# A change to a kernel

A Trainium2 kernel in Tile for eight cores. Each change is traced through the code before it is run; then its result is given, and at the end why.

## The inputs

From the reference program:

~~~python
kernel_name = 'mk_conv_seq_d2_conv_nchw64_9b43a4'
~~~

The reference program's inputs, by name, type and shape, before any split over the cores:

~~~text
x: bfloat16 [8, 64, 64, 64]
L0_conv_g_w: bfloat16 [32, 64]
L0_conv_g_b: bfloat16 [32]
L0_conv_theta_w: bfloat16 [32, 64]
L0_conv_theta_b: bfloat16 [32]
L0_conv_phi_w: bfloat16 [32, 64]
L0_conv_phi_b: bfloat16 [32]
L0_conv_W_w: bfloat16 [64, 32]
L0_conv_W_b: bfloat16 [64]
L0_conv_Wz1_w: bfloat16 [64, 32]
L0_conv_Wz1_b: bfloat16 [64]
L0_conv_mb: bfloat16 [32, 256]
L1_conv_weight: bfloat16 [64, 64]
~~~

## The kernel

This version passes the check below. Lines that stand in the diff are not repeated here, as marked.

~~~python
import concourse.bass as bass
import concourse.tile as tile
from concourse import mybir
from concourse.masks import make_identity
BF = mybir.dt.bfloat16
# ... lines 6 to 18 stand in the diff
def kernel(tc, ins, outs):
    nc = tc.nc
# ... lines 21 to 289 stand in the diff
        nc.tensor.matmul(pf[0:1, 0:1], gsum[:], onecol[:], start=True, stop=True)
        nc.vector.tensor_copy(fr[0:1, 0:1], pf[0:1, 0:1])
# ... lines 292 to 360 stand in the diff
~~~

## The check

Each version is built for the chip and then run in the instruction-level simulator with its race detector on. The run must end, and the outputs must be finite and agree with the reference within bounds. A version can fail by a data race, a semaphore race, a deadlock, NaN or inf, wrong values, a read of memory that it has not written, or a refusal by the build. The simulator fills memory that was never written with NaN and refuses most reads of bytes that still belong to an earlier tile. Tile gives a tile its slot at its first write; tiles of one tag take their slots in the order in which the code first writes them, while other ready work may be reordered; a deadlock over slots is found when the kernel is built.

## Change 1, to the kernel above

~~~diff
--- before.py
+++ after.py
@@ -6,13 +6,16 @@
 F32 = mybir.dt.float32
 AF = mybir.ActivationFunctionType
 OP = mybir.AluOpType
+AX = mybir.AxisListType
 C = 64
 N = 4096
 CI = 32
 NT = 8
 NJ = 32
-G = 3
+K2 = 85.0
+DL = -92.0
 LO, HI = 1e-20, 1e25
+BLO, BHI = 15.0, 175.0
 FORCE = 0
 def input_shard_spec():
     return {"x": (("core_a", "core_b", "hbm"), None, None, None)}
@@ -21,269 +24,443 @@
     out = outs[0]
     groups = [list(range(8))]
     scale = float(CI) ** -0.5
+    bufs = {"e3": 6, "e2": 14, "es": 10, "et": 2}
     with (
         tc.sbuf_pool(name="const", bufs=1) as cp,
         tc.sbuf_pool(name="work", bufs=2) as wp,
-        tc.sbuf_pool(name="epool", bufs=4) as ep,
-        tc.psum_pool(name="ps", bufs=2) as ps,
+        tc.sbuf_pool(name="epool", bufs=2) as ep,
+        tc.psum_pool(name="ps3", bufs=1) as ps3,
+        tc.psum_pool(name="ps2", bufs=1) as ps2,
         tc.psum_pool(name="pacc", bufs=1) as pacc,
-        tc.psum_pool(name="pm", bufs=1) as pm,
+        tc.psum_pool(name="pm", bufs=2) as pm,
     ):
         xin = ins["x"].rearrange("b c h w -> (b c) (h w)")
         col = lambda n: ins[n].rearrange("(c o) -> c o", o=1)
-        ttb = cp.tile([32, 65], BF, name="ttb")
-        ppb = cp.tile([32, 65], BF, name="ppb")
-        xq = cp.tile([128, N], BF, name="xq")
-        nc.scalar.dma_start(out=ttb[:, 0:64], in_=ins["L0_conv_theta_w"][:, :])
-        nc.sync.dma_start(out=ppb[:, 0:64], in_=ins["L0_conv_phi_w"][:, :])
-        nc.scalar.dma_start(out=ttb[:, 64:65], in_=col("L0_conv_theta_b"))
-        nc.sync.dma_start(out=xq[0:64, 0:512], in_=xin[:, 0:512])
-        nc.scalar.dma_start(out=xq[0:64, 512:1024], in_=xin[:, 512:1024])
-        nc.sync.dma_start(out=xq[0:64, 1024:2560], in_=xin[:, 1024:2560])
+        tw = cp.tile([32, 65], BF, name="tw")
+        pw = cp.tile([32, 65], BF, name="pw")
+        xs = cp.tile([65, N], BF, name="xs")
+        YX = cp.tile([128, N], BF, name="YX")
+        mbs = cp.tile([128, 256], BF, name="mbs")
         mbc = cp.tile([32, 256], BF, name="mbc")
-        nc.scalar.dma_start(out=ppb[:, 64:65], in_=col("L0_conv_phi_b"))
-        nc.scalar.dma_start(out=mbc[:], in_=ins["L0_conv_mb"][:, :])
-        nc.sync.dma_start(out=xq[0:64, 2560:4096], in_=xin[:, 2560:4096])
-        wg = cp.tile([96, 64], BF, name="wg")
-        gw = cp.tile([64, 32], BF, name="gw")
+        wg = cp.tile([32, 64], BF, name="wg")
+        w2 = cp.tile([128, 64], BF, name="w2")
+        wwst = cp.tile([64, 64], BF, name="wwst")
+        bst = cp.tile([128, 4], BF, name="bst")
+        ident = cp.tile([128, 128], BF, name="ident")
+        onecol = cp.tile([128, 1], BF, name="onecol")
+        warm = cp.tile([128, 1], F32, name="warm")
+        nc.sync.dma_start(out=tw[:, 0:64], in_=ins["L0_conv_theta_w"][:, :])
+        nc.scalar.dma_start(out=pw[:, 0:64], in_=ins["L0_conv_phi_w"][:, :])
+        nc.sync.dma_start(out=xs[0:64, 0:512], in_=xin[:, 0:512])
+        nc.scalar.dma_start(out=tw[:, 64:65], in_=col("L0_conv_theta_b"))
+        nc.scalar.dma_start(out=pw[:, 64:65], in_=col("L0_conv_phi_b"))
+        nc.sync.dma_start(out=xs[0:64, 512:1536], in_=xin[:, 512:1536])
+        nc.sync.dma_start(out=wg[:], in_=ins["L0_conv_g_w"][:, :])
+        nc.sync.dma_start(out=xs[0:64, 1536:2560], in_=xin[:, 1536:2560])
+        nc.sync.dma_start(out=xs[0:64, 2560:N], in_=xin[:, 2560:N])
+        nc.sync.dma_start(out=mbs[96:128, :], in_=ins["L0_conv_mb"][:, :])
+        nc.sync.dma_start(out=mbc[:], in_=ins["L0_conv_mb"][:, :])
+        nc.vector.memset(warm[:], 0.0)
+        nc.vector.memset(xs[64:65, 0:512], 1.0)
+        nc.scalar.activation(warm[:], warm[:], AF.Exp)
+        make_identity(nc, ident[:])
+        nc.gpsimd.memset(xs[64:65, 512:1536], 1.0)
+        nc.gpsimd.memset(xs[64:65, 1536:N], 1.0)
+        vg = cp.tile([128, NJ, 33], BF, name="vg")
         vmb = cp.tile([128, 2, 33], BF, name="vmb")
-        wwst = cp.tile([64, 64], BF, name="wwst")
-        w1 = cp.tile([64, 64], BF, name="w1")
-        bst = cp.tile([128, 8], BF, name="bst")
-        nc.gpsimd.dma_start(out=wg[0:32, :], in_=ins["L0_conv_g_w"][:, :])
-        nc.gpsimd.dma_start(out=wwst[:, 0:32], in_=ins["L0_conv_W_w"][:, :])
-        nc.gpsimd.dma_start(out=wwst[:, 32:64], in_=ins["L0_conv_Wz1_w"][:, :])
-        nc.sync.dma_start(out=w1[:], in_=ins["L1_conv_weight"][:, :])
-        for r in range(2):
-            nc.sync.dma_start(out=bst[r * 64:(r + 1) * 64, 2:3], in_=col("L0_conv_W_b"))
-            nc.sync.dma_start(out=bst[r * 64:(r + 1) * 64, 3:4], in_=col("L0_conv_Wz1_b"))
-        nc.sync.dma_start(out=bst[0:32, 4:5], in_=col("L0_conv_g_b"))
-        warm = cp.tile([128, 1], F32, name="warm")
-        nc.vector.memset(warm[:], 0.0)
-        nc.scalar.activation(warm[:], warm[:], AF.Exp)
-        nc.vector.memset(xq[64:128, 0:512], 1.0)
-        nc.vector.memset(xq[64:128, 512:N], 1.0)
-        lu = cp.tile([64, 128], BF, name="lu")
-        kb = cp.tile([128, 256], BF, name="kb")
-        U = cp.tile([128, N], BF, name="U")
-        lb = cp.tile([32, 128], BF, name="lb")
-        pw = pm.tile([128, 512], F32, name="pmt2", tag="pm")
-        nc.tensor.matmul(pw[0:64, 0:65], ppb[:, 0:64], ttb[:], start=True, stop=True)
-        nc.vector.tensor_copy(lu[:, 0:64], pw[0:64, 0:64])
-        nc.vector.tensor_scalar(lu[:, 64:128], pw[0:64, 64:65].to_broadcast([64, 64]), 1.0 / 64, None, OP.mult)
-        def u_step(t, p, eng):
-            nc.tensor.matmul(p, lu[:], xq[0:64, t * 512:(t + 1) * 512], start=True, stop=True)
-        def u_evac(t, p, eng):
-            sl = slice(t * 512, (t + 1) * 512)
-            if eng == "v":
-                nc.vector.tensor_copy(U[:, sl], p)
-            else:
-                nc.scalar.copy(U[:, sl], p)
-        onecol = cp.tile([128, 1], BF, name="onecol")
-        nc.gpsimd.memset(onecol[:], 1.0)
-        ident = cp.tile([128, 128], BF, name="ident")
-        make_identity(nc, ident[:])
-        for k in range(0, 8, 3):
-            pt = ps.tile([128, G * 512], F32, name="st", tag="s")
-            for b, t in enumerate(range(k, min(8, k + 3))):
-                u_step(t, pt[:, b * 512:(b + 1) * 512], None)
-            for b, t in enumerate(range(k, min(8, k + 3))):
-                u_evac(t, pt[:, b * 512:(b + 1) * 512], "v" if t % 3 != 1 else "s")
-        nc.vector.tensor_copy(lb[:, 0:64], ppb[:, 0:64])
-        nc.vector.tensor_scalar(lb[:, 64:128], ppb[:, 64:65].to_broadcast([32, 64]), 1.0 / 64, None, OP.mult)
-        pk = pm.tile([128, 512], F32, name="pmt2", tag="pm")
-        nc.tensor.matmul(pk[:, 0:256], lb[:], mbc[:], start=True, stop=True)
-        nc.vector.tensor_scalar(kb[:], pk[:, 0:256], scale, None, OP.mult)
-        vg = cp.tile([128, NJ, 33], BF, name="vg")
         nc.gpsimd.memset(vg[:, :, 32:33], 1.0)
         nc.gpsimd.memset(vmb[:, :, 32:33], 1.0)
-        mbT = pm.tile([128, 512], BF, name="pmt", tag="pm")
-        nc.tensor.transpose(mbT[:, 0:32], mbc[:, 0:128], ident[0:32, 0:32])
-        nc.tensor.transpose(mbT[:, 32:64], mbc[:, 128:256], ident[0:32, 0:32])
-        nc.tensor.transpose(mbT[0:64, 64:128], wwst[:], ident[0:64, 0:64])
-        nc.tensor.transpose(mbT[0:64, 128:160], wg[0:32, :], ident[0:32, 0:32])
-        ww = cp.tile([64, 128], BF, name="ww")
-        nc.vector.tensor_copy(gw[:], mbT[0:64, 128:160])
-        nc.vector.tensor_copy(vmb[:, :, 0:32], mbT[:, 0:64].rearrange("p (k c) -> p k c", c=32))
-        nc.vector.tensor_copy(ww[:, 0:64], mbT[0:64, 64:128])
-        nc.vector.tensor_copy(ww[:, 64:128], mbT[0:64, 64:128])
+        nc.gpsimd.memset(onecol[:], 1.0)
+        nc.sync.dma_start(out=wwst[:, 0:32], in_=ins["L0_conv_W_w"][:, :])
+        nc.sync.dma_start(out=wwst[:, 32:64], in_=ins["L0_conv_Wz1_w"][:, :])
+        nc.sync.dma_start(out=YX[64:128, :], in_=xin[:, :])
+        for r in range(2):
+            pr = slice(r * 64, (r + 1) * 64)
+            nc.sync.dma_start(out=w2[pr, :], in_=ins["L1_conv_weight"][:, :])
+            nc.sync.dma_start(out=bst[pr, 0:1], in_=col("L0_conv_W_b"))
+            nc.sync.dma_start(out=bst[pr, 1:2], in_=col("L0_conv_Wz1_b"))
+        nc.sync.dma_start(out=bst[0:32, 2:3], in_=col("L0_conv_g_b"))
+        def bank(dt=F32, name="pmt2"):
+            return pm.tile([128, 512 if dt == F32 else 1024], dt, name=name, tag="pm")
+        TH = cp.tile([128, N], BF, name="TH")
+        PH = cp.tile([128, N], BF, name="PH")
+        lt = cp.tile([65, 128], BF, name="lt")
+        lp = cp.tile([65, 128], BF, name="lp")
+        eye4 = ident[0:32, 0:32].rearrange("p (r c) -> p r c", r=1).to_broadcast([32, 4, 32])
+        p = bank()
+        nc.tensor.matmul(p[0:65, 0:128].rearrange("p (r c) -> p r c", r=4), tw[:], eye4, start=True, stop=True)
+        nc.vector.tensor_copy(lt[:], p[0:65, 0:128])
+        p = bank()
+        nc.tensor.matmul(p[0:65, 0:128].rearrange("p (r c) -> p r c", r=4), pw[:], eye4, start=True, stop=True)
+        nc.vector.tensor_copy(lp[:], p[0:65, 0:128])
+        nc.vector.memset(lp[64:65, 0:96], 0.0)
+        def proj(dst, w, t, eng):
+            sl = slice(t * 512, (t + 1) * 512)
+            p = bank()
+            nc.tensor.matmul(p[:], w[:], xs[:, sl], start=True, stop=True)
+            if eng == "s":
+                nc.scalar.copy(dst[:, sl], p[:])
+            else:
+                nc.vector.tensor_copy(dst[:, sl], p[:])
+        gw = cp.tile([64, 32], BF, name="gw")
+        def values(t):
+            p = bank()
+            for j in range(4):
+                jj = t * 4 + j
+                nc.tensor.matmul(p[:, j * 32:(j + 1) * 32], xs[0:64, jj * 128:(jj + 1) * 128], gw[:], start=True, stop=True)
+            nc.vector.tensor_copy(vg[:, t * 4:(t + 1) * 4, 0:32], p[:, 0:128].rearrange("p (j c) -> p j c", c=32))
+        proj(TH, lt, 0, "s")
+        proj(PH, lp, 0, "v")
+        wz = cp.tile([128, 128], BF, name="wz")
+        bf = cp.tile([128, 4], F32, name="bf")
+        zbias = bf[:, 1:2]
+        def setup_g():
+            p = bank(BF, "pmt")
+            nc.tensor.transpose(p[0:64, 0:32], wg[:], ident[0:32, 0:32])
+            nc.vector.tensor_copy(gw[:], p[0:64, 0:32])
+        def setup_m():
+            p = bank(BF, "pmt")
+            nc.tensor.transpose(p[:, 0:32], mbc[:, 0:128], ident[0:32, 0:32])
+            nc.tensor.transpose(p[:, 32:64], mbc[:, 128:256], ident[0:32, 0:32])
+            nc.tensor.transpose(p[0:64, 64:128], wwst[:], ident[0:64, 0:64])
+            nc.vector.tensor_scalar(mbs[96:128, :], mbs[96:128, :], scale, None, OP.mult)
+            nc.vector.tensor_copy(vmb[:, :, 0:32], p[:, 0:64].rearrange("p (k c) -> p k c", c=32))
+            for h in range(2):
+                nc.vector.tensor_copy(wz[0:64, h * 64:(h + 1) * 64], p[0:64, 64:128])
+        def setup_b():
+            p = bank()
+            nc.tensor.matmul(p[:, 0:1], wz[0:32, :], bst[0:32, 2:3], start=True, stop=True)
+            nc.vector.tensor_add(bf[:, 0:1], bst[:, 0:1], bst[:, 1:2])
+            nc.vector.tensor_add(bf[:, 1:2], bf[:, 0:1], p[:, 0:1])
         for h in range(2):
-            pg = pm.tile([128, 512], F32, name="pmt2", tag="pm")
-            for j in range(16):
-                jj = h * 16 + j
-                nc.tensor.matmul(pg[:, j * 32:(j + 1) * 32], xq[0:64, jj * 128:(jj + 1) * 128], gw[:], start=True, stop=True)
-            nc.vector.tensor_copy(vg[:, h * 16:(h + 1) * 16, 0:32], pg[:].rearrange("p (j c) -> p j c", c=32))
-        pb = pm.tile([128, 512], F32, name="pmt2", tag="pm")
-        bf = cp.tile([128, 8], F32, name="bf")
-        nc.tensor.matmul(pb[:, 0:1], ww[0:32, :], bst[0:32, 4:5], start=True, stop=True)
-        nc.vector.tensor_add(bf[:, 2:3], bst[:, 2:3], bst[:, 3:4])
-        nc.vector.tensor_add(bf[:, 3:4], bf[:, 2:3], pb[:, 0:1])
-        zbias = bf[:, 3:4]
-        ident2 = cp.tile([64, 128], BF, name="ident2")
-        nc.gpsimd.tensor_copy(ident2[:, 0:64], ident[0:64, 0:64])
-        nc.gpsimd.tensor_copy(ident2[:, 64:128], ident[0:64, 0:64])
-        negone = cp.tile([64, 64], BF, name="negone")
-        nc.gpsimd.memset(negone[:], -1.0 / 64)
+            nc.gpsimd.tensor_copy(wz[64:128, h * 64:(h + 1) * 64], ident[64:128, 64:128])
+        neg = cp.tile([128, 128], BF, name="neg")
+        nc.gpsimd.memset(neg[:], -1.0 / 128)
         zd = cp.tile([128, N], BF, name="zd")
         zk = cp.tile([128, N], BF, name="zk")
         zq = cp.tile([128, N], BF, name="zq")
-        nc.gpsimd.memset(zk[64:128, :], 1.0)
+        nc.gpsimd.memset(zk[64:96, :], 1.0)
+        nc.gpsimd.memset(zq[96:128, :], 1.0)
+        sel = cp.tile([128, 1], BF, name="sel")
+        nc.gpsimd.memset(sel[:], 0.0)
+        nc.gpsimd.memset(sel[64:96, :], 1.0)
+        half = cp.tile([128, 64], BF, name="half")
+        nc.gpsimd.tensor_scalar(half[:], w2[:], 0.5, None, OP.mult)
+        wcol = cp.tile([128, NJ], F32, name="wcol")
+        cacc = cp.tile([128, NT, 260], F32, name="cacc")
         vc = cp.tile([128, NJ, 65], BF, name="vc")
         nc.gpsimd.memset(vc[:, :, 64:65], 1.0)
         every = cp.tile([128, NT, 8, 260], BF, name="every")
         mine = cp.tile([128, NT, 260], BF, name="mine")
         nc.gpsimd.memset(mine[:, NT - 1, 256:260], 0.0)
-        lall = cp.tile([128, NT, 12], F32, name="lall")
-        state = {}
-        def scoresA(t, tiles):
-            st = ps.tile([128, G * 512], F32, name="st", tag="s")
-            qs = slice(t * 512, (t + 1) * 512)
-            for b, (kind, j) in enumerate(tiles):
+        wbias = cp.tile([128, 1], F32, name="wbias")
+        nc.gpsimd.memset(wbias[:], 0.5 * (DL - K2))
+        lab = cp.tile([128, NT, 8], F32, name="lab")
+        lcc = cp.tile([128, NT, 4], F32, name="lcc")
+        ball = cp.tile([128, NT, 4], F32, name="ball")
+        okf = cp.tile([128, 4], F32, name="okf")
+        cur = [0]
+        live = {k: 0 for k in bufs}
+        citems = []
+        chains = []
+        mustrun = {}
+        class Buf:
+            def __init__(self, tag, shape, refs):
+                while live[tag] >= bufs[tag]:
+                    assert citems or mustrun, tag
+                    if citems:
+                        citems.pop(0)[2]()
+                    else:
+                        k = min(mustrun)
+                        for _, f in mustrun.pop(k):
+                            f()
+                live[tag] += 1
+                self.tag, self.refs = tag, refs
+                self.t = ep.tile(shape, BF, name=tag, tag=tag, bufs=bufs[tag])
+            def done(self, k=1):
+                self.refs -= k
+                if self.refs == 0:
+                    live[self.tag] -= 1
+        def score_tile(width):
+            if width == 3:
+                return ps3.tile([128, 1536], F32, name="st3", tag="s3")
+            return ps2.tile([128, 1024], F32, name="st2", tag="s2")
+        acc_of = {}
+        def emit_A(n, tiles, width):
+            e = Buf("e%d" % width, [128, width * 512], len(tiles))
+            st = score_tile(width)
+            for b, (t, j) in enumerate(tiles):
                 o = st[:, b * 512:(b + 1) * 512]
-                lhs = kb if kind == "b" else U
-                nc.tensor.matmul(o, lhs[:, j * 128:(j + 1) * 128], xq[:, qs], start=True, stop=True)
-            return st
-        def scoresC(t, tiles):
-            st = ps.tile([128, G * 512], F32, name="st", tag="s")
-            for b, (kind, j) in enumerate(tiles):
-                nc.tensor.matmul(st[:, b * 512:(b + 1) * 512], zk[:, j * 128:(j + 1) * 128], zq[:, t * 512:(t + 1) * 512],
-                                 start=True, stop=True)
-            return st
-        def expo(st, n):
-            e = ep.tile([128, G * 512], BF, name="e", tag="e")
-            nc.scalar.activation(e[:, 0:n * 512], st[:, 0:n * 512], AF.Exp)
-            return e
-        def pv(key, e, tiles, last):
-            ph, t = key
-            if key not in state:
-                state[key] = pacc.tile([128, 512], F32, name="acc", tag="acc")
-                first = True
-            else:
-                first = False
-            acc = state[key]
-            for b, (kind, j) in enumerate(tiles):
-                for it in range(4):
-                    lhs = e[:, b * 512 + it * 128: b * 512 + (it + 1) * 128]
-                    if ph == "A":
-                        off = it * 66 + (33 if kind == "b" else 0)
-                        rhs, w = (vmb[:, j, :] if kind == "b" else vg[:, j, :]), 33
-                    else:
-                        off, rhs, w = it * 65, vc[:, j, :], 65
-                    nc.tensor.matmul(acc[:, off:off + w], lhs, rhs, start=first, stop=last and b == len(tiles) - 1,
-                                     skip_group_check=True)
-                    first = False
+                qs = slice(t * 512, (t + 1) * 512)
+                if j >= NJ:
+                    nc.tensor.matmul(o, mbs[96:128, (j - NJ) * 128:(j - NJ + 1) * 128], PH[96:128, qs], start=True, stop=True,
+                                     tile_position=(96, 0))
+                else:
+                    r = slice(b * 32, b * 32 + 32)
+                    nc.tensor.matmul(o, PH[r, j * 128:(j + 1) * 128], TH[r, qs], start=True, stop=True, tile_position=(b * 32, 0))
+            w = len(tiles) * 512
+            nc.scalar.activation(e.t[:, 0:w], st[:, 0:w], AF.Exp)
+            def run():
+                for b, (t, j) in enumerate(tiles):
+                    first = t not in acc_of
+                    if first:
+                        acc_of[t] = pacc.tile([128, 512], F32, name="acc", tag="acc")
+                    for it in range(4):
+                        off = it * 66 + (33 if j >= NJ else 0)
+                        nc.tensor.matmul(acc_of[t][:, off:off + 33], e.t[:, b * 512 + it * 128: b * 512 + (it + 1) * 128],
+                                         vmb[:, j - NJ, :] if j >= NJ else vg[:, j, :],
+                                         start=first, stop=j == NJ + 1, skip_group_check=True)
+                        first = False
+                    e.done()
+                    if j == NJ + 1:
+                        f = epiA(t)
+                        f[0]()
+                        chains.append([cur[0] + 2, [(264, f[1], 2), (300, f[2], 2), (300, f[3], 2), (250, f[4], 1)]])
+            mustrun.setdefault(n + LAG, []).append((100 * len(tiles), run))
+            return 240 + 160 * len(tiles)
         def epiA(t):
-            acc = state[("A", t)]
-            av = acc[:, 0:264].rearrange("p (i k c) -> p (i k) c", i=4, c=33)
+            av = acc_of[t][:, 0:264].rearrange("p (i k c) -> p (i k) c", i=4, c=33)
             yy = wp.tile([128, 4, 64], BF, name="yy")
-            YY = wp.tile([64, 512], BF, name="YY")
-            zsq = wp.tile([64, 512], BF, name="zsq")
+            zsq = wp.tile([128, 512], BF, name="zsq")
             qs = slice(t * 512, (t + 1) * 512)
             def s0():
                 rl = wp.tile([128, 8, 1], F32, name="rl")
-                nc.vector.tensor_copy(lall[:, t, 0:8], av[:, :, 32])
+                nc.vector.tensor_copy(lab[:, t, :], av[:, :, 32])
                 nc.vector.reciprocal(rl[:], av[:, :, 32:33])
                 nc.vector.tensor_tensor(yy[:].rearrange("p i (k c) -> p (i k) c", c=32), av[:, :, 0:32],
                                         rl[:].to_broadcast([128, 8, 32]), OP.mult)
             def s1():
-                p = pm.tile([128, 512], BF, name="pmt", tag="pm")
+                p = bank(BF, "pmt")
                 for it in range(4):
                     nc.tensor.transpose(p[0:64, it * 128:(it + 1) * 128], yy[:, it, :], ident[:])
-                nc.vector.tensor_copy(YY[:], p[0:64, :])
+                nc.vector.tensor_copy(YX[0:64, qs], p[0:64, 0:512])
             def s2():
-                p = pm.tile([128, 512], F32, name="pmt2", tag="pm")
-                nc.tensor.matmul(p[:], ww[:], YY[:], start=True, stop=False)
-                nc.tensor.matmul(p[:], ident2[:], xq[0:64, qs], start=False, stop=True)
+                p = bank()
+                nc.tensor.matmul(p[:], wz[:], YX[:, qs], start=True, stop=True)
                 nc.vector.tensor_scalar(zd[:, qs], p[:], zbias, None, OP.add)
                 nc.gpsimd.tensor_copy(zk[0:64, qs], zd[0:64, qs])
                 nc.gpsimd.tensor_copy(zq[0:64, qs], zd[0:64, qs])
-                nc.vector.tensor_mul(zsq[:], zd[0:64, qs], zd[0:64, qs])
+                nc.vector.tensor_mul(zsq[:], zd[:, qs], zd[:, qs])
             def s3():
-                p = pm.tile([128, 512], F32, name="pmt2", tag="pm")
-                nc.tensor.matmul(p[64:128, :], negone[:], zsq[:], start=True, stop=True)
-                nc.vector.tensor_copy(zq[64:128, qs], p[64:128, :])
+                p = bank()
+                nc.tensor.matmul(p[:], neg[:], zsq[:], start=True, stop=True)
+                nc.vector.tensor_copy(zq[64:96, qs], p[64:96, :])
+                nc.vector.tensor_copy(zk[96:128, qs], p[96:128, :])
             def s4():
-                p = pm.tile([128, 512], F32, name="pmt2", tag="pm")
+                p = bank()
                 for it in range(4):
                     j = t * 4 + it
-                    nc.tensor.matmul(p[:, it * 64:(it + 1) * 64], zd[0:64, j * 128:(j + 1) * 128], w1[:], start=True, stop=True)
+                    nc.tensor.matmul(p[:, it * 64:(it + 1) * 64], zd[:, j * 128:(j + 1) * 128], half[:], start=True, stop=True)
+                    nc.tensor.matmul(p[:, 256 + it:257 + it], zq[:, j * 128:(j + 1) * 128], sel[:], start=True, stop=True)
                 nc.vector.tensor_copy(vc[:, t * 4:(t + 1) * 4, 0:64], p[:, 0:256].rearrange("p (j c) -> p j c", c=64))
+                nc.vector.tensor_copy(ball[:, t, :], p[:, 256:260])
+                nc.scalar.activation(wcol[:, t * 4:(t + 1) * 4], ball[:, t, :], AF.Exp, bias=wbias[:], scale=-0.5)
+                new_units(t)
             return [s0, s1, s2, s3, s4]
-        def send(t, n):
-            with tc.collective(replica_groups=groups, shared_outs=[every[:, t]], sems=1) as cc:
-                (recv,) = cc.sems
-                inc = cc.remote_dma_broadcast_einops(every[:, t, :, 0:n], mine[:, t, 0:n], remote_sem=recv,
-                                                     repeat="R p f -> S p R f")
-                cc.wait_inc(recv, inc, acquire=[every[:, t]])
+        cqueue = []
+        got = {t: 0 for t in range(NT)}
+        pend = []
+        class Unit:
+            def __init__(self, t, u, sym):
+                self.t, self.u, self.sym = t, u, sym
+                self.e = [None] * 4
+                self.d = [None] * 4
+        def new_units(t):
+            if t < NT - 1:
+                us = [Unit(t, t, False)] + [Unit(t, u, True) for u in range(t)]
+            else:
+                us = [Unit(u, t, False) for u in range(t)] + [Unit(t, u, False) for u in range(t + 1)]
+            for v in us:
+                for k in range(4):
+                    cqueue.append([cur[0] + 2, v, k])
+        def emit_C(n, tiles, width):
+            sym = tiles[0][0].sym
+            kk = 128 if sym else 96
+            e = Buf("e%d" % width, [128, width * 512], sum(5 if sym else 1 for _ in tiles))
+            st = score_tile(width)
+            for b, (v, k) in enumerate(tiles):
+                j = v.u * 4 + k
+                nc.tensor.matmul(st[:, b * 512:(b + 1) * 512], zk[0:kk, j * 128:(j + 1) * 128],
+                                 zq[0:kk, v.t * 512:(v.t + 1) * 512], start=True, stop=True)
+            w = len(tiles) * 512
+            nc.scalar.activation(e.t[:, 0:w], st[:, 0:w], AF.Exp, bias=K2 if sym else DL)
+            ready = []
+            for b, (v, k) in enumerate(tiles):
+                v.e[k] = (e, b)
+                if not sym:
+                    v.d[k] = (e, b)
+                if k == 3:
+                    ready.append(v)
+            def scale_e():
+                for b, (v, k) in enumerate(tiles):
+                    if v.d[k] is None:
+                        d = Buf("es", [128, 512], 1)
+                        w = wcol[:, v.u * 4 + k:v.u * 4 + k + 1]
+                        if v.d[k] is None:
+                            nc.vector.tensor_scalar(d.t[:], e.t[:, b * 512:(b + 1) * 512], w, w, OP.mult, OP.mult)
+                            v.d[k] = (d, 0)
+                            e.done()
+            if sym:
+                for v, k in tiles:
+                    v.fix = getattr(v, "fix", []) + [scale_e]
+                mustrun.setdefault(n + LAG, []).append((0, scale_e))
+            for v in ready:
+                items(v, n + LAG)
+            return 263 * len(tiles) + 109
+        def add(t, p):
+            got[t] += 1
+            if got[t] == 1:
+                nc.vector.tensor_copy(cacc[:, t, :], p[:, 0:260])
+            elif got[t] < NT:
+                nc.vector.tensor_tensor(cacc[:, t, :], p[:, 0:260], cacc[:, t, :], OP.add)
+            else:
+                f = epiC(t, p)
+                f[0]()
+                chains.append([cur[0] + 1, [(140, f[1], 1), (0, f[2], 1)]])
+        def items(v, ready):
+            def direct():
+                if v.sym:
+                    for f in v.fix:
+                        f()
+                p = bank()
+                for k in range(4):
+                    d, b = v.d[k]
+                    for it in range(4):
+                        nc.tensor.matmul(p[:, it * 65:(it + 1) * 65], d.t[:, b * 512 + it * 128: b * 512 + (it + 1) * 128],
+                                         vc[:, v.u * 4 + k, :], start=k == 0 and it == 0, stop=k == 3, skip_group_check=True)
+                    d.done()
+                add(v.t, p)
+            et = []
+            def trans(h):
+                if h == 0:
+                    et.append(Buf("et", [128, 4, 512], 1))
+                pt = bank(BF, "pmt")
+                for i in range(2):
+                    it = h * 2 + i
+                    for k in range(4):
+                        e, b = v.e[k]
+                        nc.tensor.transpose(pt[:, i * 512 + k * 128: i * 512 + (k + 1) * 128],
+                                            e.t[:, b * 512 + it * 128: b * 512 + (it + 1) * 128], ident[:])
+                        e.done()
+                for i in range(2):
+                    w = wcol[:, v.t * 4 + h * 2 + i: v.t * 4 + h * 2 + i + 1]
+                    nc.vector.tensor_scalar(et[0].t[:, h * 2 + i, :], pt[:, i * 512:(i + 1) * 512], w, w, OP.mult, OP.mult)
+            def mirrored():
+                p = bank()
+                for it in range(4):
+                    for k in range(4):
+                        nc.tensor.matmul(p[:, k * 65:(k + 1) * 65], et[0].t[:, it, k * 128:(k + 1) * 128],
+                                         vc[:, v.t * 4 + it, :], start=it == 0 and k == 0, stop=it == 3, skip_group_check=True)
+                et[0].done()
+                add(v.u, p)
+            if v.sym:
+                citems.append([ready, 540, lambda: trans(0)])
+                if pend:
+                    citems.append([ready, 540, pend.pop()])
+                citems.append([ready, 540, lambda: trans(1)])
+                citems.append([ready, 540, direct])
+                pend.append(mirrored)
+            else:
+                citems.append([ready, 540, direct])
+                if pend:
+                    citems.append([ready, 540, pend.pop()])
+        def send(cc, t, n):
+            recv = cc.sems[t]
+            inc = cc.remote_dma_broadcast_einops(every[:, t, :, 0:n], mine[:, t, 0:n], remote_sem=recv, repeat="R p f -> S p R f")
+            cc.wait_inc(recv, inc, acquire=[every[:, t]])
             ov = out.rearrange("r c h w -> c r (h w)")
             for a in range(2):
-                (nc.sync if a == 0 else nc.gpsimd).dma_start(
-                    out=ov[:, :, t * 512 + a * 256: t * 512 + (a + 1) * 256], in_=every[a * 64:(a + 1) * 64, t, :, 0:256])
-        def epiC(t):
-            acc = state[("C", t)]
-            av = acc[:, 0:260].rearrange("p (i c) -> p i c", c=65)
+                nc.sync.dma_start(out=ov[:, :, t * 512 + a * 256: t * 512 + (a + 1) * 256],
+                                  in_=every[a * 64:(a + 1) * 64, t, :, 0:256])
+        def in_range(dst, src, n, lo, hi):
+            ok = wp.tile([128, 64], F32, name="ok")
+            nc.vector.tensor_scalar(ok[:, 0:n], src, lo, None, OP.is_ge)
+            nc.vector.scalar_tensor_tensor(ok[:, 0:n], src, hi, ok[:, 0:n], OP.is_le, OP.mult)
+            nc.vector.tensor_reduce(dst, ok[:, 0:n], AX.X, OP.min)
+        sent = [0]
+        def epiC(t, acc):
             yo = wp.tile([128, 2, 2, 64], BF, name="yo")
             def s0():
+                sm = wp.tile([128, 260], F32, name="csum")
+                nc.vector.tensor_tensor(sm[:], acc[:, 0:260], cacc[:, t, :], OP.add)
+                av = sm[:].rearrange("p (i c) -> p i c", c=65)
                 rl = wp.tile([128, 4, 1], F32, name="rlc")
-                nc.vector.tensor_copy(lall[:, t, 8:12], av[:, :, 64])
-                if t == NT - 1:
-                    ok = wp.tile([128, NT * 12], F32, name="ok")
-                    lf = lall[:].rearrange("p t k -> p (t k)")
-                    nc.vector.tensor_scalar(ok[:], lf, LO, None, OP.is_ge)
-                    nc.vector.scalar_tensor_tensor(ok[:], lf, HI, ok[:], OP.is_le, OP.mult)
-                    with nc.allow_low_precision("0 or 1"):
-                        nc.vector.tensor_reduce(mine[:, t, 256:257], ok[:], mybir.AxisListType.X, OP.min)
                 nc.vector.reciprocal(rl[:], av[:, :, 64:65])
                 for a in range(2):
                     nc.vector.tensor_tensor(yo[:, :, a, :], av[:, 2 * a:2 * a + 2, 0:64],
                                             rl[:, 2 * a:2 * a + 2].to_broadcast([128, 2, 64]), OP.mult)
+                nc.vector.tensor_copy(lcc[:, t, :], av[:, :, 64])
+                if t == NT - 1:
+                    in_range(okf[:, 2:3], lcc[:].rearrange("p t k -> p (t k)"), NT * 4, 1e-38, 1e36)
+                    with nc.allow_low_precision("0 or 1"):
+                        nc.vector.tensor_reduce(mine[:, t, 256:257], okf[:, 0:3], AX.X, OP.min)
             def s1():
-                p = pm.tile([128, 512], BF, name="pmt", tag="pm")
+                p = bank(BF, "pmt")
                 for h in range(2):
                     nc.tensor.transpose(p[:, h * 128:(h + 1) * 128], yo[:, h].rearrange("p a c -> p (a c)"), ident[:])
                 for a in range(2):
                     pr = slice(a * 64, (a + 1) * 64)
-                    nc.vector.tensor_tensor(mine[pr, t, 0:256], p[pr, 0:256], zd[pr, t * 512 + a * 256: t * 512 + (a + 1) * 256], OP.add)
+                    nc.vector.tensor_tensor(mine[pr, t, 0:256], p[pr, 0:256],
+                                            zd[pr, t * 512 + a * 256: t * 512 + (a + 1) * 256], OP.add)
             def s2():
-                send(t, 260 if t == NT - 1 else 256)
+                send(cc, t, 260 if t == NT - 1 else 256)
             return [s0, s1, s2]
-        def phase(ph, t):
-            tl = ([("b", 0), ("b", 1)] + [("a", j) for j in range(NJ)]) if ph == "A" else [("c", j) for j in range(NJ)]
-            ng = -(-len(tl) // G)
-            sizes = [len(tl) // ng + (1 if g < len(tl) % ng else 0) for g in range(ng)]
-            res, o = [], 0
-            for g, s in enumerate(sizes):
-                res.append((ph, t, tl[o:o + s], g == ng - 1))
-                o += s
-            return res
-        order = []
-        for t in range(NT):
-            order.append(("A", t))
-            if t == NT - 1:
-                for u in range(NT):
-                    order.append(("C", u))
-        seq = [g for p in order for g in phase(*p)]
-        agenda = {}
         LAG = 2
-        es = {}
-        for n in range(len(seq) + LAG + 8):
-            if n < len(seq):
-                ph, t, tiles, last = seq[n]
-                st = (scoresA if ph == "A" else scoresC)(t, tiles)
-                es[n] = expo(st, len(tiles))
-            m = n - LAG
-            if 0 <= m < len(seq):
-                ph, t, tiles, last = seq[m]
-                pv((ph, t), es.pop(m), tiles, last)
-                if last:
-                    for k, f in enumerate((epiA if ph == "A" else epiC)(t)):
-                        agenda.setdefault(n + k, []).append(f)
-            for f in agenda.pop(n, []):
-                f()
-        for k in sorted(agenda):
-            for f in agenda[k]:
-                f()
-        pf = pm.tile([128, 512], F32, name="pmt2", tag="pm")
+        aq = [(t, j) for t in range(NT) for j in range(NJ + 2)]
+        for n, f in [(0, setup_g), (0, lambda: proj(PH, lp, 1, "v")), (1, lambda: values(0)), (1, lambda: proj(PH, lp, 2, "v")),
+                     (2, lambda: values(1)), (2, lambda: proj(PH, lp, 3, "v")), (3, lambda: values(2)),
+                     (4, lambda: proj(PH, lp, 4, "v")), (4, lambda: values(3)), (5, lambda: proj(PH, lp, 5, "v")), (5, lambda: values(4)),
+                     (6, lambda: proj(PH, lp, 6, "v")), (7, lambda: values(5)), (8, lambda: proj(PH, lp, 7, "v")),
+                     (8, lambda: values(6)), (9, lambda: values(7)), (10, setup_m), (11, setup_b)] + [
+                     (12 + t, lambda t=t: proj(TH, lt, t, "v")) for t in range(1, NT)]:
+            mustrun.setdefault(n, []).append((430, f))
+        credit = 0.0
+        n = 0
+        with (
+            tc.collective(replica_groups=groups, shared_outs=[every[:]], sems=8) as cc,
+            tc.manual_schedule(engines={mybir.EngineType.PE, mybir.EngineType.Activation, mybir.EngineType.DVE}),
+        ):
+            checked = False
+            while aq or cqueue or citems or chains or mustrun or pend:
+                cur[0] = n
+                width = 3 if n % 2 == 0 else 2
+                ntile = 0
+                can_c = bool(cqueue) and cqueue[0][0] <= n
+                if aq and (width == 3 or not can_c):
+                    tiles, aq = aq[:width], aq[width:]
+                    credit -= emit_A(n, tiles, width)
+                    ntile = len(tiles)
+                elif can_c:
+                    tiles = []
+                    while cqueue and len(tiles) < width and cqueue[0][0] <= n and (not tiles or cqueue[0][1].sym == tiles[0][0].sym):
+                        q = cqueue.pop(0)
+                        tiles.append((q[1], q[2]))
+                    credit -= emit_C(n, tiles, width)
+                    ntile = len(tiles)
+                credit = min(credit + (ntile * 427 + 51 if ntile else 500), 1200)
+                for cost, f in mustrun.pop(n, []):
+                    f()
+                    credit -= cost
+                for c in list(chains):
+                    if c[0] <= n:
+                        cost, f, gap = c[1].pop(0)
+                        f()
+                        credit -= cost
+                        c[0] = n + gap
+                        if not c[1]:
+                            chains.remove(c)
+                while citems and citems[0][0] <= n and credit > 0:
+                    cost, f = citems.pop(0)[1:]
+                    f()
+                    credit -= cost
+                if pend and not aq and not cqueue and not citems:
+                    citems.append([n + 1, 540, pend.pop()])
+                if not checked and not aq and got[0] == NT:
+                    checked = True
+                    in_range(okf[:, 0:1], lab[:].rearrange("p t k -> p (t k)"), NT * 8, LO, HI)
+                    in_range(okf[:, 1:2], ball[:].rearrange("p t k -> p (t k)"), NT * 4, -BHI, -BLO)
+                n += 1
+        pf = bank()
         fr = cp.tile([1, 8], mybir.dt.int32, name="fr")
         gsum = cp.tile([128, 1], BF, name="gsum")
         nc.vector.tensor_reduce(gsum[:], every[:, NT - 1, :, 256], mybir.AxisListType.X, OP.min)
@@ -292,69 +469,73 @@
         good = nc.values_load(fr[0:1, 0:1], min_val=0, max_val=128)
         with tc.If(good < 128 + FORCE):
             fin = zk
-            def attend(q, nk, kp, keys, vals, w, acc):
+            def attend(q, nk, keys, vals, w, acc):
                 mx = wp.tile([128, 9], F32, name="mx")
                 ks = min(512, nk)
                 nch = nk // ks
                 for k in range(nch):
-                    p = ps.tile([128, G * 512], F32, name="st", tag="s")
-                    nc.tensor.matmul(p[:, 0:ks], q, keys[0:kp, k * ks:(k + 1) * ks], start=True, stop=True)
+                    p = score_tile(2 + k % 2)
+                    nc.tensor.matmul(p[:, 0:ks], q, keys[:, k * ks:(k + 1) * ks], start=True, stop=True)
                     nc.vector.tensor_reduce(mx[:, k:k + 1], p[:, 0:ks], mybir.AxisListType.X, OP.max)
                 nc.vector.tensor_reduce(mx[:, 8:9], mx[:, 0:nch], mybir.AxisListType.X, OP.max)
                 nc.vector.tensor_scalar(mx[:, 8:9], mx[:, 8:9], -1.0, None, OP.mult)
                 for k in range(nch):
-                    p = ps.tile([128, G * 512], F32, name="st", tag="s")
-                    nc.tensor.matmul(p[:, 0:ks], q, keys[0:kp, k * ks:(k + 1) * ks], start=True, stop=True)
-                    e = ep.tile([128, G * 512], BF, name="e", tag="e")
+                    p = score_tile(2 + k % 2)
+                    nc.tensor.matmul(p[:, 0:ks], q, keys[:, k * ks:(k + 1) * ks], start=True, stop=True)
+                    e = ep.tile([128, 1536], BF, name="e3", tag="e3", bufs=bufs["e3"])
                     nc.scalar.activation(e[:, 0:ks], p[:, 0:ks], AF.Exp, bias=mx[:, 8:9])
-                    pt = pm.tile([128, 512], BF, name="pmt", tag="pm")
+                    pt = bank(BF, "pmt")
                     for b in range(ks // 128):
                         nc.tensor.transpose(pt[:, b * 128:(b + 1) * 128], e[:, b * 128:(b + 1) * 128], ident[:])
-                    et = ep.tile([128, G * 512], BF, name="e", tag="e")
+                    et = ep.tile([128, 1536], BF, name="e3", tag="e3", bufs=bufs["e3"])
                     nc.vector.tensor_copy(et[:, 0:ks], pt[:, 0:ks])
                     for b in range(ks // 128):
                         j = k * (ks // 128) + b
                         nc.tensor.matmul(acc[:, 0:w], et[:, b * 128:(b + 1) * 128], vals[:, j, :], start=j == 0, stop=j == nk // 128 - 1)
             with tc.For_i(0, NJ, 1) as i:
                 qs = bass.ds(i * 128, 128)
-                xt = wp.tile([128, 128], BF, name="xt")
+                xt = wp.tile([128, 2, 128], BF, name="xt")
+                yx = wp.tile([128, 128], BF, name="yx")
                 yv = wp.tile([128, 64], BF, name="yv")
-                nc.vector.tensor_copy(xt[:], xq[:, qs])
-                for h, (nk, keys, vals) in enumerate([(N, U, vg), (256, kb, vmb)]):
+                nc.vector.tensor_copy(xt[:, 0, :], TH[:, qs])
+                nc.vector.tensor_copy(xt[:, 1, :], PH[:, qs])
+                nc.vector.tensor_copy(yx[64:128, :], YX[64:128, qs])
+                for h, (q, nk, keys, vals) in enumerate([(xt[0:32, 0, :], N, PH[0:32, :], vg),
+                                                         (xt[96:128, 1, :], 256, mbs[96:128, :], vmb)]):
                     acc = pacc.tile([128, 512], F32, name="acc", tag="acc")
-                    attend(xt[:], nk, 128, keys, vals, 33, acc)
+                    attend(q, nk, keys, vals, 33, acc)
                     rl = wp.tile([128, 1], F32, name="rs")
                     nc.vector.reciprocal(rl[:], acc[:, 32:33])
                     nc.vector.tensor_scalar(yv[:, h * 32:(h + 1) * 32], acc[:, 0:32], rl[:], None, OP.mult)
-                p = pm.tile([128, 512], BF, name="pmt", tag="pm")
+                p = bank(BF, "pmt")
                 nc.tensor.transpose(p[0:64, 0:128], yv[:], ident[:])
-                yt = wp.tile([64, 128], BF, name="yt")
-                nc.vector.tensor_copy(yt[:], p[0:64, 0:128])
-                p = pm.tile([128, 512], F32, name="pmt2", tag="pm")
-                nc.tensor.matmul(p[:, 0:128], ww[:], yt[:], start=True, stop=False)
-                nc.tensor.matmul(p[:, 0:128], ident2[:], xt[0:64, :], start=False, stop=True)
+                nc.vector.tensor_copy(yx[0:64, :], p[0:64, 0:128])
+                p = bank()
+                nc.tensor.matmul(p[:, 0:128], wz[:], yx[:], start=True, stop=True)
                 zt = wp.tile([128, 128], BF, name="zt")
                 nc.vector.tensor_scalar(zt[:], p[:, 0:128], zbias, None, OP.add)
                 nc.vector.tensor_copy(zd[:, qs], zt[:])
-                p = pm.tile([128, 512], F32, name="pmt2", tag="pm")
-                nc.tensor.matmul(p[:, 0:64], zt[0:64, :], w1[:], start=True, stop=True)
+                p = bank()
+                nc.tensor.matmul(p[:, 0:64], zt[:], half[:], start=True, stop=True)
                 nc.vector.tensor_copy(vc[:, bass.ds(i, 1), 0:64], p[:, 0:64].rearrange("p (o c) -> p o c", o=1))
             with tc.For_i(0, NJ, 1) as i:
                 qs = bass.ds(i * 128, 128)
                 zt = wp.tile([128, 128], BF, name="zt")
                 nc.vector.tensor_copy(zt[:], zd[:, qs])
                 acc = pacc.tile([128, 512], F32, name="acc", tag="acc")
-                attend(zt[0:64, :], N, 64, zd, vc, 65, acc)
+                attend(zt[0:64, :], N, zd[0:64, :], vc, 65, acc)
                 rl = wp.tile([128, 1], F32, name="rs")
                 nc.vector.reciprocal(rl[:], acc[:, 64:65])
                 y2 = wp.tile([128, 2, 64], BF, name="y2")
                 for h in range(2):
                     nc.vector.tensor_scalar(y2[:, h, :], acc[:, 0:64], rl[:], None, OP.mult)
-                p = pm.tile([128, 512], BF, name="pmt", tag="pm")
+                p = bank(BF, "pmt")
                 nc.tensor.transpose(p[:, 0:128], y2[:].rearrange("p h c -> p (h c)"), ident[:])
                 nc.vector.tensor_tensor(fin[:, qs], p[:, 0:128], zt[:], OP.add)
             for t in range(NT):
                 for a in range(2):
                     pr = slice(a * 64, (a + 1) * 64)
                     nc.vector.tensor_copy(mine[pr, t, 0:256], fin[pr, t * 512 + a * 256:t * 512 + (a + 1) * 256])
-                send(t, 256)
+            with tc.collective(replica_groups=groups, shared_outs=[every[:]], sems=8) as cc:
+                for t in range(NT):
+                    send(cc, t, 256)
~~~

### Trace

1. Hunks in order.
   - Constants: `G` goes; `K2`, `DL`, `BLO`, `BHI` come.
   - Pools: `ps3` (3 banks), `ps2` (2), `pacc` (1), `pm` with bufs=2 (2). `epool` has tags e3×6, e2×14, es×10, et×2.
   - Loads and setup: `xs` [65,N], `YX`, `mbs`, `mbc`, weights; `TH` and `PH` [128,N] are projected 512 columns at a time through `proj`.
   - Phase A: `emit_A` uses 32-row tiles. Phase C uses units with mirrored blocks, `wcol`, `cacc`.
   - The driver is one `while` loop over `n`, with `mustrun`, `chains` and `citems`, under `manual_schedule` for PE, Activation and DVE. One collective has 8 semaphores.
   - Fallback: `attend` takes new operands, and a second collective sends the result.

2. PSUM space. `st3` [128,1536] F32 is 6 KiB, 3 banks. `st2` is 2 banks, `acc` 1, and `pm` 2 KiB × 2, with `1024` BF also 2 KiB. The sum is 8 of the 8 banks.

3. SBUF space, per partition. xs, YX, TH, PH, zd, zk and zq take 56 KiB. `every` is 33280 B, `cacc` 8320, vc 4160, `mine` 4160, vg 2112. e3 is 18432, e2 28672, es 10240, et 8192. With about 10 KiB for `work` and a few KiB of small constants the total is near 185 KiB, against about 208 KiB usable. The margin is ample.

4. Setup operands. `nc.tensor.matmul(p[0:65, 0:128]..., tw[:], eye4, ...)` contracts 32 rows and writes 65 partitions, 128 columns. It puts four copies of the weight into `lt`, with the bias in row 64. `xs[64:65]` is set to 1 by three memsets covering 0:512, 512:1536 and 1536:N, so row 64 is complete. `lp[64:65, 0:96]` is zeroed, which leaves the bias only in the fourth copy, used with `mbs`.

5. Are the row tiles legal? `r = slice(b * 32, b * 32 + 32)` with `tile_position=(b * 32, 0)` matches the start partition for b=0..2, and `mbs[96:128]` pairs with (96, 0). The Trainium skill's PSUM page says that different row tiles must not write one bank at once. Here each b writes its own 512-column fp32 slice, which is its own bank, so the tiles of one group are apart.

6. The driver, first trips. `width = 3 if n % 2 == 0 else 2`, and `aq` lists (t, j) for j in 0..33. `cqueue` is empty until the first `s4`, so `emit_A` runs on every early trip. It runs before `for cost, f in mustrun.pop(n, [])`.
   - n=0: j 0..2, reading TH and PH columns 0:512, written by `proj(TH, lt, 0, "s")` and `proj(PH, lp, 0, "v")` before the loop.
   - n=1: j 3, 4. j=4 needs PH block 1, run at n=0.
   - n=3: j 8, 9 need PH block 2, run at n=1.
   - n=4: j 10..12 need block 3, run at n=2.
   - n=6: j 15..17 need block 4, run at n=4.
   - n=8: j 20..22 need block 5, run at n=5.
   - n=9: j 23, 24 need block 6, run at n=6.
   - n=11: j 28, 29 need block 7, run at n=8.
   
   All PH blocks are written in an earlier trip than their first read.

7. Values. `values(0)` needs `gw` from `setup_g` at n=0 and runs at n=1. The first `run` is at n=2. `vmb` and the scaled `mbs` come from `setup_m` at n=10. Their first use is tile index 32, (0, 32): trips n=0..11 consume 30 tiles, so n=12 takes 30, 31, 32. That read is ordered.

8. When is `TH` for t=1 first read? The entries `(12 + t, lambda t=t: proj(TH, lt, t, "v"))` for t in 1..7 put block 1 at n=13. After n=12, 33 tiles are gone. At n=13 the width is 2, so `tiles, aq = aq[:width], aq[width:]` takes index 33 = (0, 33) and index 34 = (1, 0). For the second tile b=1 and qs=512:1024, and the line is `nc.tensor.matmul(o, PH[r, ...], TH[r, qs], ...)`, reading `TH[32:64, 512:1024]`.
   Only `proj(TH, lt, 0, "s")` has written TH by then, columns 0:512. The mustrun entry for 13 is popped after `emit_A` in the same trip.

9. Could something bring that projection forward or the read back?
   - `Buf` drains `mustrun` early only when `live[tag] >= bufs[tag]`. A buffer lives from n to n+2, so e2 has at most about two live of 14, and e3 two of 6.
   - `can_c` is false: `cqueue` is filled only by `new_units` in `s4` of tile 0's chain. That chain is appended by the `run` holding (0, 33), at n=15.
   - No other line writes `TH`.
   
   The read therefore precedes the write in program order, and PE order is kept inside `manual_schedule`. A dependency tracker sees only a write after a read there, and would make the projection wait for the matmul.

10. Consequence: 32 rows × 512 columns of TH were never written and hold the NaN fill. The matmul reads them and feeds `st[:, 512:1024]`, the exponential and then `acc`. `in_range` on `lab` might set the flag low and take the fallback, which recomputes from a complete TH, but the read has already happened. Later blocks are safe: index 68, (2, 0), falls at n=27 or later, while its projection is at n=14.

11. The rest, briefly. `bias=K2` passes a float; the skill describes immediate bias for ACTIVATE, but the printed lines do not show how the builder encodes it. `zk` rows 64:96 are ones and 96:128 come from `s3`; `zq` rows 64:96 come from `s3` and 96:128 are ones, so the K=128 and K=96 products are filled in. The eight sends use separate semaphores `cc.sems[t]`.

12. Weighing: the read of `TH[32:64, 512:1024]` at n=13 is certain on every schedule and comes early in the run. It is forecast as a read of never-written memory. NaN on the way is the other name for the same fault, and a build refusal over the float bias is the smaller risk.

Verdict before the run: it reads memory that it has not written, or goes out of bounds (chance of passing: 5 in 100).

### Result

The version read memory that it had not written, or went out of bounds.

~~~text
concourse.bass_interp.WorkerFailure: Worker process crashed during simulation: 1 (exit code 1), 2 (exit code 1), 3 (exit code 1), 4 (exit code 1), 5 (exit code 1), 6 (exit code 1), 7 (exit code 1), 8 (exit code 1)
Worker 1 raised RuntimeError: Attempt to read data for sbuf tensor TH_163 (id: 21) accessed memory that's uninitialized
(The other workers' errors are in this exception's `raised`, and on stderr.)
~~~

## Trying a fix

Steps 8 to 10 found this fault: the message's uninitialized sbuf tensor TH_163 is `TH`, whose block 1 is read at n=13, before that trip's projection. A repair must place the projection at n=12 or earlier; `11 + t` does so and keeps one projection per trip.

~~~diff
--- before.py
+++ after.py
@@ -413,5 +413,5 @@
                      (6, lambda: proj(PH, lp, 6, "v")), (7, lambda: values(5)), (8, lambda: proj(PH, lp, 7, "v")),
                      (8, lambda: values(6)), (9, lambda: values(7)), (10, setup_m), (11, setup_b)] + [
-                     (12 + t, lambda t=t: proj(TH, lt, t, "v")) for t in range(1, NT)]:
+                     (11 + t, lambda t=t: proj(TH, lt, t, "v")) for t in range(1, NT)]:
             mustrun.setdefault(n, []).append((430, f))
         credit = 0.0
~~~

Block 1 of `TH` is now written at n=12, after that trip's scores for tiles 30 to 32 and before n=13 reads (1, 0). Blocks 2 to 7 follow at n=13 to 18, well before n=27. No buffer is added, and each projection still takes one `pm` bank briefly. The remaining risk is a fault in phase C, the early buffer drains or the sends that the early crash hid; the printed orders there look sound. Chance of passing: 82 in 100.

The patched version passed the check.

The run confirms the order at n=12 and n=13, and that nothing hidden behind the early crash fails the check: phase C, the buffer drains and the sends pass with it. The patched version was not run on a chip. The patch cures the fault by moving the producer ahead of its reader. It gives up no part of the change: the projections of `TH` blocks 1 to 7 come one trip earlier, block 0 stays before the loop, and no other printed producer needs mending. The "must" of the try was too strict: what the read needs is that the projection comes before the matmul for (1, 0) in the code, and a call ahead of `emit_A` at n=13 would give that too. The result does not show whether the recompute under `tc.If` was taken.

## Why change 1 failed

The deciding rule comes from the message: here the matmul's read of unwritten memory is refused. The order comes from the code.

A chip would be harmed (not run): the matmul for (1, 0) would take stale bytes as tile 1's queries on every schedule. `in_range` could at best trigger the recompute by chance. In the earlier kernel queries came from `xq`, filled by DMA and memsets before the scores.

The trace in hindsight. The forecast before the first run was right. Step 8 decided it: the entries before n=13 recount to 33, index 34 is (1, 0), and the pop follows `emit_A`. Step 9 rightly closed the ways for the projection to move earlier. The trips of step 6 recount correctly. The simulator ran, so the build accepted the float bias that steps 11 and 12 left open, and the patched version passes with it. The PSUM and SBUF space of steps 2 and 3 is settled likewise.

To carry over. When a hand-written schedule keys producers to loop trips, count at which trip each block is first read, including a group that straddles two tiles, and check whether that trip emits its reads before it pops its producers.
